# A change to a kernel

A Trainium2 kernel in raw Bass. Each change is traced through the code before it is run; then its result is given, and at the end why.

## The inputs

From the reference program:

~~~python
kernel_name = 'mk_vit_tower_d1_tok_img768_r4_5d4c5c'
~~~

The reference program's inputs, by name, type and shape:

~~~text
x: float32 [16, 3, 112, 112]
L0_tok_conv1_w: float32 [64, 3, 3, 3]
L0_tok_conv1_b: float32 [64]
L0_tok_gn1_g: float32 [64]
L0_tok_gn1_b: float32 [64]
L0_tok_rconv1_w: float32 [64, 64, 3, 3]
L0_tok_rconv1_b: float32 [64]
L0_tok_gn2_g: float32 [64]
L0_tok_gn2_b: float32 [64]
L0_tok_rconv2_w: float32 [64, 64, 3, 3]
L0_tok_rconv2_b: float32 [64]
L0_tok_proj_w: float32 [192, 64, 16, 16]
L0_tok_proj_b: float32 [192]
L0_tok_row_emb: float32 [256, 192]
L0_tok_col_emb: float32 [256, 192]
L0_attn_Wqkv: float32 [192, 576]
L0_attn_bqkv: float32 [576]
L0_attn_Wproj: float32 [192, 192]
L0_attn_bproj: float32 [192]
L0_ffn_gumbel_weights: float32 [3]
L0_ffn_n1l_g: float32 [192]
L0_ffn_n1l_b: float32 [192]
L0_ffn_n1s_g: float32 [192]
L0_ffn_n1s_b: float32 [192]
L0_ffn_w_qkv: float32 [192, 576]
L0_ffn_w_proj: float32 [192, 192]
L0_ffn_b_proj: float32 [192]
L0_ffn_n2l_g: float32 [192]
L0_ffn_n2l_b: float32 [192]
L0_ffn_n2s_g: float32 [192]
L0_ffn_n2s_b: float32 [192]
L0_ffn_w_fc1: float32 [192, 768]
L0_ffn_b_fc1: float32 [768]
L0_ffn_w_fc2: float32 [768, 192]
L0_ffn_b_fc2: float32 [192]
~~~

## The kernel

This version passes the check below. Parts that the changes do not touch are left out, as marked.

~~~python
import concourse.bass as bass
from concourse import mybir
from contextlib import ExitStack
import numpy as np
F32, F16 = mybir.dt.float32, mybir.dt.float16
ALU, ACT = mybir.AluOpType, mybir.ActivationFunctionType
B, C, P, CH, E = 16, 3, 16, 64, 192
HP = 7
ROWS = B * HP
NPAT = ROWS * HP
SL, WD = 9, 18
PAD = SL * WD
HALF = 8 * P
U = 8
Q = 4
UNITS = NPAT // U
GU = 14
GROUPS = UNITS // GU
G = GU * U
FU = E // U
RUN = (U - 1) * PAD + 8 * WD + P
PLANE = (NPAT + 2 * U + 1) * PAD
# ... lines 23 to 25 left out
TR = 55
DENSE = SL * P
NCH = 6
CHN = [22, 22, 21, 21, 21, 21]
CHS = [sum(CHN[:c]) for c in range(NCH)]
WCH = max(CHN)
W1_READY = W_READY = 9
class Chain:
    def __init__(self, eng, sem, base):
        self.eng, self.sem, self.at = eng, sem, base
    def did(self, ins):
        ins.then_inc(self.sem, 1)
# ... lines 38 to 44 stand in the diff
        def sb(name, shape, dt=F32):
            return ctx.enter_context(nc.sbuf_tensor("sb_" + name, shape, dt))
        def sem(name):
            return ctx.enter_context(nc.semaphore(name))
        whi = sb("whi", [128, HALF, E], F16)
        wlo = sb("wlo", [128, 2, WCH, E], F16)
        arena = sb("arena", [128, 2, 2 * G * HALF], F16)
        g2 = arena[:, :, :].rearrange("p b (h g n) -> p b h g n", h=2, g=G)
        f32q = sb("f32q", [128, U * DENSE])
        g1f = f32q[:, 0:U * HALF].rearrange("p (g n) -> p g n", g=U)
        ghl = [sb(f"ghl_{i}", [128, 2, U * PAD], F16) for i in range(2)]
        g2f = sb("g2f", [128, U, HALF])
# ... lines 57 to 67 left out
        gsc = [sb(f"gsc_{s}", [128, w]) for s, w in enumerate(wide)]
        gsh = [sb(f"gsh_{s}", [128, w]) for s, w in enumerate(wide)]
        wid = sb("wid", [128, 2, 3, U])
        eps = sb("eps", [128, 2, U])
# ... lines 72 to 77 stand in the diff
        xhl = b0[0:ROWS, n:n + 12 * 7 * PAD].rearrange("p (q n) -> p q n", q=12)
        n += 12 * 7 * PAD
        fws = b0[:, n:n + 1536].rearrange("p (h t m) -> p h t m", h=2, t=6)
        n += 1536
        tws = b0[:, n:n + 2 * TR].rearrange("p (h m) -> p h m", h=2)
        n += 2 * TR
# ... lines 84 to 86 left out
        wlst = b1[:, 0:HALF * E].rearrange("p (n e) -> p n e", n=HALF)
        stage = [f32q[:, :], b1[:, HALF * E:HALF * E + 2 * U * DENSE].bitcast(F32)]
        wv = wlo[0:TR, :, :, :].rearrange("p a b c -> p (a b c)").bitcast(F32)
        tev = [wv[:, i * U * DENSE:(i + 1) * U * DENSE].rearrange("p (e n) -> p e n", e=U) for i in range(2)]
        wst = whi[:, 0:24, :].rearrange("p a c -> p (a c)").bitcast(F32)
        rst32, fst32 = wst[:, 0:768], wst[:, 768:1536]
        tst32, w1st32 = wst[:, 1536:1536 + TR], wst[0:KC, 1600:1728]
# ... lines 94 to 101 left out
        s_wld, s_xld, s_wprep, s_w1s = sem("weights_loaded"), sem("x_loaded"), sem("weights_prepared"), sem("w1_placed")
        s_cst, s_xvar, s_xstd, s_xz, s_xhl, s_xch = (sem("constants"), sem("x_var"), sem("x_std"), sem("x_zeroed"),
                                               sem("x_split"), sem("x_chain"))
        s_scr, s_zero, s_padz = sem("x_stored"), sem("zero_tile"), sem("pads_zeroed")
        s_wid = sem("parameters_widened")
        s_pld = [sem(f"proj_loaded{i}") for i in range(2)]
        s_psp, s_fold, s_tps = sem("proj_split"), sem("fold_done"), sem("t_done")
        s_whi, s_wlo, s_tev = sem("w_hi"), sem("w_lo_done"), sem("t_evacuated")
        s_ts = [sem(f"t_stored{i}") for i in range(2)]
        s_wst = sem("w_lo_stored")
        s_wch = [sem(f"w_chunk{i}") for i in range(2)]
        s_im = [sem(f"im_loaded{i}") for i in range(2)]
        s_c1, s_rc = sem("conv1_done"), sem("rconv_done")
        s_ms, s_st, s_rd = ([sem(f"{n}{s}") for s in (1, 2)] for n in ("moments", "group_means", "means_read"))
        s_dch, s_pch, s_sh = ([sem(f"{n}{s}") for s in (1, 2)] for n in ("dve_chain", "pool_chain", "affine"))
# ... lines 117 to 122 stand in the diff
            with eng.Fori(0, (GROUPS - 1) // 2) as i:
                group(2 * i + 1, 1, False)
                group(2 * i + 2, 0, False)
        def over_units(eng, g, pair, first):
            pair(g * GU, 0, first)
            with eng.Fori(1, GU // 2) as j:
                pair(g * GU + 2 * j, j, False)
        @block.sync
        def _(sp):
# ... lines 132 to 137 left out
            def load_proj(n, p):
                sp.dma_start(stage[p], a["proj"][:, bass.ds(n * (U * DENSE), U * DENSE)]).then_inc(s_pld[p], 16)
# ... lines 140 to 145 left out
            def fold_io(i, p, last):
                n = 2 * i + p
                if not last:
                    sp.wait_ge(s_psp, 2 * n + 2)
                    load_proj(n + 2, p)
                sp.wait_ge(s_tev, 3 * n + 3)
                sp.dma_start(bass.AP(tensor=ts.tensor, offset=n * (U * TR * DENSE),
                                     ap=[[DENSE, TR], [TR * DENSE, U], [1, DENSE]]),
                             tev[p][:, :, :]).then_inc(s_ts[p], 16)
            with sp.Fori(0, 3) as i:
                for p in range(2):
                    fold_io(i, p, False)
            sp.wait_ge(s_xch, 42)
            for c in range(C):
                sp.dma_start(xs.rearrange("(r w) (c n) -> r c w n", w=7, c=C)[:, c], xt[:, c]).then_inc(s_scr, 16)
            sp.wait_ge(s_xhl, 13)
            for h in range(2):
                sp.dma_start(bass.AP(tensor=scr, offset=h * 6 * PLANE, ap=[[7 * PAD, ROWS], [PLANE, 6], [1, 7 * PAD]]),
                             xhl[:, 6 * h:6 * h + 6, :]).then_inc(s_scr, 16)
            sp.wait_ge(s_zero, 1)
# ... lines 166 to 180 stand in the diff
                                 bass.AP(tensor=scr, offset=u * (U * PAD) + kx,
                                         ap=[[PLANE, 12], [WD, 2], [1, RUN]])).then_inc(s_im[p], 16)
# ... lines 183 to 188 stand in the diff
                             wlod.ap()[:, CHS[c] * E:(CHS[c] + CHN[c]) * E]).then_inc(s_wch[c % 2], 16)
            def group(g, b, first):
                if not first:
                    sp.wait_ge(s_wst, 16)
                for j in range(GU // 2):
                    for p in range(2):
                        u = g * GU + 2 * j + p
                        sp.wait_ge(s_c1, 2 * u + 3)
                        load_im(u + 2, p)
                    if not first and j < NCH:
                        load_chunk(g, j)
# ... lines 200 to 215 stand in the diff
            gp.memset(half_neg[:, :], -0.5).then_inc(s_cst, 1)
            gp.memset(half_pos[:, :], 0.5).then_inc(s_cst, 1)
            gp.memset(eps[:, 0, :], 0.0).then_inc(s_cst, 1)
            gp.memset(eps[:, 1, :], EPS * WS * WS).then_inc(s_cst, 1)
# ... lines 220 to 255 left out
        def _(act):
            def fold_step(i, p, first):
# ... lines 258 to 263 left out
                if not first:
                    act.wait_ge(s_ts[p], 16 * i)
# ... lines 266 to 303 left out
            act.sem_inc(s_g2, 4)
# ... lines 305 to 310 left out
        def _(pe):
# ... lines 312 to 328 left out
            def fold_step(i, p, first):
                n = 2 * i + p
                pe.wait_ge(s_psp, 2 * n + 2)
                for q in range(2):
                    if not first:
                        pe.wait_ge(s_wlo, 2 * (n - 2) + q + 1)
# ... lines 335 to 349 left out
            def conv1(q, p):
                v = im[p][:, :].rearrange("p (g r w) -> p g r w", g=U, r=SL)
                nc.tensor.matmul(c1[q][:, :], w1s[:, :], v[:, q * Q:q * Q + Q, 0:8, 0:P], start=True, stop=True)
                nc.tensor.matmul(c1[q][0:CH, :].rearrange("p (g n) -> p g n", g=Q)[:, :, 0:P], w1s[:, 0:CH],
                                 v[:, q * Q:q * Q + Q, 8, 0:P], start=True, stop=True).then_inc(s_c1, 1)
# ... lines 355 to 367 left out
            def chunk_waits(g, c):
# ... lines 369 to 371 left out
                pe.wait_ge(s_wch[c % 2], 16 * ((NCH // 2) * (g - 1) + c // 2 + 1))
            def emit(u, q, p, g, b, first, im_count, s_idx=None):
# ... lines 374 to 378 left out
                if s_idx is not None and s_idx >= 4:
# ... lines 380 to 382 left out
                    lo, hi = (CHS[c] + (CHN[c] * (part + x)) // 4 for x in range(2))
# ... lines 384 to 387 left out
                if last is not None and part == 3:
                    last.then_inc(s_pj if c == NCH - 1 else s_pc, 1)
                    if c == NCH - 1:
                        pe.sem_inc(s_pc, 1)
# ... lines 392 to 412 left out
            pe.sem_inc(s_c1, 1)
            pe.sem_inc(s_pc, 2)
            pe.sem_inc(s_pj, 1)
            pe.wait_ge(s_w1s, 32)
            pe.wait_ge(s_im[0], 96)
            pe.wait_ge(s_tev, 3 * FU)
            pe.wait_ge(s_wlo, 2 * FU)
# ... lines 420 to 428 left out
            for c in range(NCH):
                chunk_waits(GROUPS, c)
                last = run(project(0, CHS[c], CHS[c] + CHN[c]))
                last.then_inc(s_pj if c == NCH - 1 else s_pc, 1)
        @block.vector
        def _(dve):
# ... lines 435 to 438 left out
            v.tensor_tensor(tst32[:, TR - 1:TR], par[:, 0:1], par[:, 6:7], ALU.add).then_inc(s_wprep, 1)
            dve.wait_ge(s_wprep, 1)
            n = 1
            for src, dst in ((rst32, rws), (fst32, fws), (tst32, tws), (w1st32, w1hl)):
                hi, lo = (dst[:, k].rearrange("p a b -> p (a b)") if len(dst.shape) == 4 else dst[:, k, :] for k in range(2))
                v.tensor_scalar(hi, src, WS, None, ALU.mult).then_inc(s_wprep, 1)
                dve.wait_ge(s_wprep, n + 1)
                v.scalar_tensor_tensor(lo, src, WS, hi, ALU.mult, ALU.subtract).then_inc(s_wprep, 1)
                n += 2
            assert n == W1_READY == W_READY
            def proj_split(i, p, first):
# ... lines 450 to 453 left out
                hi, lo = (ghl[p][:, h, :].rearrange("p (r w) -> p r w", w=WD)[:, :, 1:17] for h in range(2))
                src = stage[p].rearrange("p (r w) -> p r w", w=P)
                v.tensor_scalar(hi, src, WS, None, ALU.mult).then_inc(s_psp, 1)
                dve.wait_ge(s_psp, 2 * n + 1)
                v.scalar_tensor_tensor(lo, src, WS, hi, ALU.mult, ALU.subtract).then_inc(s_psp, 1)
            def w_lo(i, p):
                n = 2 * i + p
                for q in range(2):
                    dve.wait_ge(s_whi, 2 * n + q + 1)
                    sl = bass.ds(n * U + q * Q, Q)
                    v.scalar_tensor_tensor(wlst[:, :, sl].rearrange("p n e -> p e n"),
                                           rc[p][q][:, :].rearrange("p (e n) -> p e n", e=Q), 1.0 / WS,
                                           whi[:, :, sl].rearrange("p n e -> p e n"), ALU.mult,
                                           ALU.subtract).then_inc(s_wlo, 1)
# ... lines 468 to 486 left out
            v.tensor_scalar(xsd[:, 2, :], xsd[:, 1, :], 1e-6, float(P) ** 0.5, ALU.add, ALU.mult).then_inc(s_xvar, 1)
# ... lines 488 to 496 left out
            for q in range(6):
                c, pr = q // 2, q % 2
                src = xt[:, c].rearrange("p w (r k j) -> p w r k j", k=2, j=P)[:, :, :, pr, :]
                dst = [xhl[:, 6 * h + q, :].rearrange("p (w r j) -> p w r j", w=7, r=SL)[:, :, 1:9, 1:17]
                       for h in range(2)]
                v.tensor_copy(dst[0], src).then_inc(s_xhl, 1)
                dve.wait_ge(s_xhl, 2 * q + 2)
                v.tensor_tensor(dst[1], src, dst[0], ALU.subtract).then_inc(s_xhl, 1)
# ... lines 505 to 520 left out
            dve.wait_ge(s_tps, FU)
            dve.wait_ge(s_padz, 3)
            dve.wait_ge(s_scr, 16 * 8)
            v.sem_inc(s_rd[0], 1)
            v.sem_inc(s_rd[1], 1)
            v.sem_inc(s_pjr, 1)
            v.sem_inc(s_sp2, 2)
            def channel_stats(stage_, s, n0, src, at):
                for m in range(Q):
                    v.bn_stats(bn6[s][:, at + m, :], src[:, m * HALF:(m + 1) * HALF]).then_inc(s_dch[stage_], 1)
            def moments(stage_, s, n0):
# ... lines 532 to 538 left out
                v.scalar_tensor_tensor(ms[s][:, 1, :, :], b6[:, :, :, 2], 2.0 / HALF, ms[s][:, 1, :, :], ALU.mult,
                                       ALU.add).then_inc(s_ms[stage_], 1)
            def read_means(stage_, s, n):
                dve.wait_ge(s_st[stage_], n + 1)
                v.tensor_tensor(mst[s][:, :, :], st[:, 0:2 * wide[s]].rearrange("p (a b) -> p a b", a=2),
                                eps[:, :, 0:wide[s]], ALU.add).then_inc(s_rd[stage_], 1)
            def split1(k, q, p):
                dve.wait_ge(s_g1, k + 1)
                src = g1f[:, q * Q:q * Q + Q, :].rearrange("p g (r w) -> p g r w", w=P)
                hi, lo = (ghl[p][:, h, :].rearrange("p (g r w) -> p g r w", g=U, r=SL)[:, q * Q:q * Q + Q, :, 1:17]
# ... lines 549 to 555 left out
                for half, to, at in parts:
                    ins = v.tensor_tensor(lo[half, :, to, :], src[half, :, at, :], hi[half, :, to, :], ALU.subtract)
                ins.then_inc(s_sp1, 1)
            def split2(k, q, buf, slot):
                dve.wait_ge(s_g2, k + 5)
                src = g2f[:, q * Q:q * Q + Q, :]
                hi, lo = (g2[:, buf, h, bass.ds(slot, Q), :] for h in range(2))
                v.tensor_copy(hi, src).then_inc(s_sp2h, 1)
                dve.wait_ge(s_sp2h, k + 1)
                v.tensor_tensor(lo, src, hi, ALU.subtract).then_inc(s_sp2, 1)
            def group(g, b, first):
# ... lines 567 to 588 left out
                def pair(u0, j, first, head):
                    for p in range(2):
                        for q in range(2):
                            if head and p == 1 and q == 1:
                                dve.wait_ge(s_pj, g if not first else 1)
                            slot(u0 + p, q, p, j, head, first)
                pair(g * GU, 0, first, True)
                with dve.Fori(1, GU // 2) as j:
                    pair(g * GU + 2 * j, j, False, False)
            def tokens(g):
                dve.wait_ge(s_pj, g + 2)
                dve.wait_ge(s_emb, 16 * g + 16)
# ... lines 601 to 611 left out
            dve.wait_ge(s_wst, 16)
            with dve.Fori(0, (GROUPS - 1) // 2) as i:
                group(2 * i + 1, 1, False)
                tokens(2 * i)
                group(2 * i + 2, 0, False)
                tokens(2 * i + 1)
            K = 2 * UNITS
            dve.wait_ge(s_rc, K)
            channel_stats(1, N2[1], None, rc[1][1], Q)
            moments(1, N2[1], 10 * (UNITS - 1) + 8)
# ... lines 622 to 627 stand in the diff
NH, HS = 12, 16
HID = 4 * E
HC = E // 2
# ... lines 631 to 637 stand in the diff
        def sem(name):
            return ctx.enter_context(nc.semaphore("t_" + name))
        ident = sb("ident", [128, 128])
        ones = sb("ones", [1, 128])
        khalf = sb("khalf", [128, NT])
# ... lines 643 to 652 stand in the diff
        mrow = sb("mrow", [1, E])
        pjb = sb("pjb", [1, E])
        embt = sb("embt", [128, NT, E])
        xst = sb("xst", [128, NT, C * P * P])
        xsT = [sb(f"xsT{i}", [128, 6, 128]) for i in range(2)]
        h = sb("h", [128, NT, E])
        xn = sb("xn", [128, NT, E])
        x2 = xst[:, :, 0:E]
# ... lines 661 to 664 left out
        xT = sb("xT", [HC, 2, NTOK])
        qkT = big[0:HC, 6144:6144 + 4 * NTOK].rearrange("p (m n) -> p m n", m=4)
        vt = big[:, 10240:10240 + 2 * NT * E].rearrange("p (i j n) -> p i j n", j=HT, n=2 * HS)
        kb = [sb(f"kb{i}", [HC, 2, 2, HT, TI]) for i in range(2)]
# ... lines 669 to 674 left out
        yT = sb("yT", [HC, 2, 128])
        wqkv = [sb(f"wqkv{i}", [HC, 2, 3 * E]) for i in range(2)]
        wpr = [sb(f"wpr{i}", [HC, 2, E]) for i in range(3)]
        qb = sb("qb", [HC, 4])
        vb = sb("vb", [1, E])
        lnp = sb("lnp", [HC, 2, 8])
        w1 = sb("w1", [HC, 2, HID])
        b1 = sb("b1", [128, 6])
        w2 = sb("w2", [128, 6, E])
        w2v = sb("w2v", [128, 3, 6, E])
# ... lines 685 to 700 stand in the diff
        y_p, y_c, yt_p, yt_c, o_p, o_c = (sem("y_psum"), sem("y_done"), sem("yT_psum"), sem("yT_copied"),
                                          sem("o_psum"), sem("o_added"))
        h_p, h_c, m_p, m_c = sem("hid_psum"), sem("hid_gelu"), sem("mlp_psum"), sem("mlp_added")
        block = ctx.enter_context(nc.Block())
# ... lines 705 to 723 stand in the diff
            ld(wpr[1][:, :, :], a["wproj2"].rearrange("(k p) n -> p k n", k=2))
            ld(qb[:, :], a["qkb"])
            ld(vb[:, :], a["vb"])
            ld(lnp[:, :, :], a["lnp"])
            ld(w1[:, :, :], a["w1"].rearrange("(k p) n -> p k n", k=2))
# ... lines 729 to 752 stand in the diff
                nc.gpsimd.tensor_tensor(rs[:, t:t + 1], ve[:, t:t + 1], khalf[:, 0:1], ALU.pow).then_inc(ln_r[n], 1)
            def kblocks(at, t):
                n = at * NT + t
                pool.wait_ge(qk_c, 8 * at + 8)
                if n >= 2:
                    pool.wait_ge(sc_p, n - 1)
                for i in range(2):
                    for k in range(2):
                        src = qkT[:, 2 + k, t * 128 + 64 * i:t * 128 + 64 * i + TI]
                        ins = nc.gpsimd.tensor_tensor(
                            kb[n % 2][:, i, k, :, :], src.unsqueeze(1).broadcast_to((HC, HT, TI)),
                            hmask[:, :].unsqueeze(2).broadcast_to((HC, HT, TI)), ALU.mult)
                ins.then_inc(kb_r, 1)
            for t in range(NT):
                rstd(0, t)
            for at in range(2):
                kblocks(at, 0)
                kblocks(at, 1)
                for t in range(NT + 2):
                    if t + 2 < NT:
                        kblocks(at, t + 2)
                    if 1 <= t <= NT:
                        rstd(1 if at == 0 else 3, t - 1)
                    if at == 0 and t >= 2:
                        rstd(2, t - 2)
        @block.scalar
        def _(act):
            act.wait_ge(d_w, 16 * NW)
            def copy(dst, src, done, **kw):
                nc.scalar.activation(dst, src, ACT.Identity if kw else ACT.Copy, **kw).then_inc(done, 1)
            for k in range(3):
                act.wait_ge(wrt_p, k + 1)
                for j in range(2):
                    copy(wrT[:, 2 * k + j, :], bank[k][:, j * E:(j + 1) * E], wrt_c)
            for t in range(NT):
                for k in range(2):
                    act.wait_ge(xt_p, 2 * t + k + 1)
                    n = (4, 2)[k]
# ... lines 791 to 796 stand in the diff
                    for k in range(2):
                        kw = {}
                        if g is not None:
                            c = g + (0 if t < NT // 2 else 2)
                            kw = dict(scale=lnp[:, k, c:c + 1], bias=lnp[:, k, c + 1:c + 2])
                        copy(xT[:, k, t * 128:(t + 1) * 128], bank[t % 4][0:HC, k * 128:(k + 1) * 128], ln_tc, **kw)
            def attention(at):
                for m in range(4):
                    for hf in range(2):
# ... lines 806 to 808 left out
                        copy(qkT[:, m, 512 * hf:512 * hf + 512], bank[4 + n % 4][0:HC, :], qk_c, **kw)
                for i in range(NT):
                    act.wait_ge(v_p, NT * at + i + 1)
                    src = bank[i % 4][:, 0:2 * E].rearrange("p (a j n) -> p a j n", a=2, j=HT)
                    copy(vt[0:64, 2 * i:2 * i + 2, :, 0:HS], src[0:64, :, :, 0:HS], v_c)
                    for k in range(2):
                        copy(vt[64:128, 2 * i + k, :, HS:2 * HS], src[64:128, 1 - k, :, HS:2 * HS], v_c)
                def exp(t):
                    n = at * NT + t
                    act.wait_ge(sc_r, n + 1)
                    nc.scalar.activation(pr[n % 2][:, :, 0:TI], pr[n % 2][:, :, 0:TI], ACT.Exp).then_inc(ex, 1)
                exp(0)
                exp(1)
                for t in range(NT + 1):
                    n = at * NT + t
                    if t < NT:
                        for k in range(2):
                            act.wait_ge(pt_p, 2 * n + k + 1)
                            m = (4, 2)[k]
                            copy(pT[:, 4 * k:4 * k + m, :], bank[4 + k][:, 0:m * 128].rearrange("p (a b) -> p a b", a=m), pt_c)
                    if t >= 1:
                        act.wait_ge(yt_p, n)
                        copy(yT[:, :, :], bank[7][0:HC, 0:256].rearrange("p (a b) -> p a b", a=2), yt_c)
                    if t + 2 < NT:
                        exp(t + 2)
            act.wait_ge(vz, 1)
# ... lines 835 to 840 left out
            for v in range(4):
                for j in range(6):
# ... lines 843 to 845 left out
                    nc.scalar.activation(hid[v % 2][:, j, :], bank[n % 4][:, :], ACT.Gelu, bias=b1[:, j:j + 1],
                                         scale=1.0).then_inc(h_c, 1)
                    n += 1
        @block.tensor
# ... lines 850 to 856 stand in the diff
                        last = nc.tensor.transpose(bank[k][:, j * E + e * HC:j * E + (e + 1) * HC],
# ... lines 858 to 868 stand in the diff
                    for j in range((4, 2)[k]):
                        m = 4 * k + j
# ... lines 871 to 877 stand in the diff
                    xt(t + 1)
                pe.wait_ge(xt_c, 2 * t + 2)
                if t >= 4:
                    pe.wait_ge(tk_c, t - 3)
                o = bank[4 + t % 4][:, 0:E]
                mm(o, ones[:, :], brow[:, 0, :], start=True, stop=False)
                for m in range(6):
                    last = mm(o, xsT[t % 2][:, m, :], wrT[:, m, :], start=False, stop=(m == 5))
                last.then_inc(tk_p, 1)
            def transposed(n, m):
                for t in range(NT):
# ... lines 889 to 891 left out
                    for k in range(2):
                        last = nc.tensor.transpose(bank[t % 4][0:HC, k * 128:(k + 1) * 128],
                                                   xn[:, t, k * HC:(k + 1) * HC], ident[:, :])
                    last.then_inc(ln_tp, 1)
            def attention(at, n_tc):
# ... lines 897 to 939 left out
                for t in range(NT + 1):
# ... lines 941 to 949 left out
                    if t >= 1:
# ... lines 951 to 953 left out
                        for k in range(2):
                            last = nc.tensor.transpose(bank[7][0:HC, k * 128:(k + 1) * 128], y[:, k * HC:(k + 1) * HC],
                                                       ident[:, :])
# ... lines 957 to 959 left out
                    if t < NT:
                        for j in range(HT):
                            if j % 4 == 0:
                                pe.wait_ge(pt_c, 2 * n + j // 4 + 1)
                            for i in range(2):
                                last = mm(bank[6][64 * i:64 * i + 64, j * 2 * HS:(j + 1) * 2 * HS],
                                          pT[:, j, 64 * i:64 * i + 64], vt[:, 2 * t + i, j, :], start=True, stop=True)
                        last.then_inc(y_p, 1)
                    if t >= 1:
                        pe.wait_ge(yt_c, n)
                        small = at == 1 and t - 1 >= NT // 2
                        wp = wpr[at + small]
                        o = bank[7][:, 256:256 + E]
                        mm(o, ones[:, :], brow[:, 1 + at + small, :], start=True, stop=False)
# ... lines 974 to 982 stand in the diff
            keep = (E, E, E // 2, E // 3)
            def hidden(v):
                for j in range(6):
# ... lines 986 to 988 left out
                    ks = [(k, min(HC, keep[v] - HC * k)) for k in range(2) if keep[v] > HC * k]
                    for x, (k, c) in enumerate(ks):
                        last = mm(bank[n % 4][:, :], w1[0:c, k, j * 128:(j + 1) * 128],
                                  xT[0:c, k, 512 * (v > 0):512 * (v > 0) + 512], start=(x == 0), stop=(x == len(ks) - 1))
                    last.then_inc(h_p, 1)
            def second(v):
                pe.wait_ge(h_c, 6 * v + 6)
                w = keep[v]
                for t in range(4):
                    o = bank[4 + t]
                    if v == 1:
                        pe.wait_ge(m_c, t + 1)
                    if v <= 1:
                        mm(o[:, 0:E], ones[:, :], brow2[:, v, :], start=True, stop=False, skip_group_check=True)
# ... lines 1003 to 1013 left out
        def _(dve):
            v = nc.vector
            count = [0]
            def link(ins):
                count[0] += 1
                ins.then_inc(dch, 1)
                dve.wait_ge(dch, count[0])
            def variance(n, t, x):
                link(v.bn_stats(st6[:, t, :], x[:, t, :]))
                link(v.bn_aggr(mv[:, t, :], st6[:, t, :]))
                v.tensor_scalar(ve[:, t:t + 1], mv[:, t, 1:2], EPS, None, ALU.add).then_inc(ln_v[n], 1)
            def normed(n, t, x, dst):
# ... lines 1026 to 1047 stand in the diff
            for i, c in enumerate((E, E // 2, E // 3)):
                link(v.tensor_scalar(mrow[:, 0:c], mrow[:, 0:c], gw[0:1, i:i + 1], None, ALU.add))
            link(v.tensor_tensor(brow[:, 3, :], brow[:, 2, :], mrow[:, :], ALU.mult))
            link(v.tensor_tensor(brow2[:, 1, :], brow2[:, 0, :], mrow[:, :], ALU.mult))
            link(v.tensor_scalar(wpr[2][:, :, :], wpr[1][:, :, :], gw[0:HC, 0:1], None, ALU.mult))
# ... lines 1053 to 1073 stand in the diff
                    dve.wait_ge(sc_p, n + 1)
                    if n >= 2:
                        dve.wait_ge(pt_p, 2 * (n - 1))
                    p, m = pr[n % 2], mx[n % 2]
                    src = [bank[2 * (n % 2) + k][:, 0:HT * TI].rearrange("p (a b) -> p a b", a=HT) for k in range(2)]
                    heads = [slice(HT * k, HT * k + HT) for k in range(2)]
                    if at == 0:
                        for k in range(2):
                            ins = v.tensor_tensor(p[:, heads[k], 0:TI], src[k],
                                                  causal[:, :].unsqueeze(1).broadcast_to((128, HT, TI)), ALU.add)
                        link(ins)
                        src = [p[:, heads[k], 0:TI] for k in range(2)]
                    for k in range(2):
                        ins = v.tensor_reduce(m[:, heads[k]], src[k], AX.X, ALU.max)
                    link(ins)
                    for k in range(2):
                        ins = v.tensor_tensor(p[:, heads[k], 0:TI], src[k],
                                              m[:, heads[k]].unsqueeze(2).broadcast_to((128, HT, TI)), ALU.subtract)
# ... lines 1092 to 1094 left out
                for t in range(NT + 1):
                    n = at * NT + t
                    if t < NT:
                        dve.wait_ge(ex, n + 1)
                        link(v.tensor_reduce(sm[n % 2][:, :], pr[n % 2][:, :, 0:TI], AX.X, ALU.add))
# ... lines 1100 to 1103 left out
                    if t < NT:
                        dve.wait_ge(y_p, n + 1)
                        dve.wait_ge(dch, count[0])
                        v.tensor_tensor(y[:, :].rearrange("p (a b) -> p a b", a=NH),
                                        bank[6][:, 0:E].rearrange("p (a b) -> p a b", a=NH),
                                        ri[n % 2][:, :].unsqueeze(2).broadcast_to((128, NH, HS)), ALU.mult).then_inc(y_c, 1)
                    if t >= 1:
                        dve.wait_ge(o_p, n)
                        v.tensor_tensor(x[:, t - 1, :], x[:, t - 1, :], bank[7][:, 256:256 + E], ALU.add).then_inc(o_c, 1)
                        dve.wait_ge(o_c, n)
                        norms(at, t - 1)
            def norms(at, t):
                if at == 0:
                    if t < NT:
                        variance(1, t, h)
                    if 1 <= t <= NT:
                        normed(1, t - 1, h, x2)
                        dve.wait_ge(ln_x[1], t)
                        variance(2, t - 1, x2)
                    if t >= 2:
                        normed(2, t - 2, x2, xn)
                else:
                    if t < NT:
                        variance(3, t, x2)
                    if 1 <= t <= NT:
                        normed(3, t - 1, x2, xn)
                        ins = v.tensor_tensor(h[:, t - 1, :], h[:, t - 1, :], x2[:, t - 1, :], ALU.add)
                        if t == NT:
                            link(ins)
# ... lines 1133 to 1137 left out
            for half in range(2):
                for t in range(4):
                    dve.wait_ge(m_p, t + 1 if half == 0 else 12 + t + 1)
                    n = 4 * half + t
                    v.tensor_tensor(h[:, n, :], h[:, n, :], bank[4 + t][:, 0:E], ALU.add).then_inc(m_c, 1)
def build_program(nc, a, out):
# ... lines 1144 to 1151 stand in the diff
    o["x"] = inp["x"].reshape(B, C, HP, P, HP, P).transpose(1, 0, 2, 4, 3, 5).reshape(C, ROWS, HP, P * P)
    names = ("conv1_b", "gn1_g", "gn1_b", "rconv1_b", "gn2_g", "gn2_b", "rconv2_b")
    o["params"] = np.stack([np.concatenate([tokp[n], tokp[n]]) for n in names], 1)
    r1 = tokp["rconv1_w"].transpose(1, 2, 3, 0)
    r2 = tokp["rconv2_w"].transpose(0, 2, 3, 1)
    rb, fb = np.zeros((2, CH, 2, 3, 2, CH), r1.dtype), np.zeros((2, CH, 2, 3, 2, CH), r1.dtype)
    for slot, hin, hout, ky in ((0, 0, 1, 0), (0, 1, 0, 0), (0, 1, 1, 1), (1, 0, 0, 1), (1, 0, 1, 2), (1, 1, 0, 2)):
        rb[hin, :, slot, :, hout] = r1[:, ky]
        fb[hin, :, slot, :, hout] = r2[:, 2 - ky, ::-1]
    o["rbands"], o["fbands"] = rb.reshape(128, 768), fb.reshape(128, 768)
    w1 = tokp["conv1_w"]
    tb = np.zeros((2, CH, TR), w1.dtype)
    for half in range(2):
        tb[half, :, 27 * half:27 * half + 27] = w1.reshape(CH, 27)
    o["tband"] = tb.reshape(128, TR)
    wb = np.zeros((KC, 2, CH), w1.dtype)
    for kx in range(3):
        for c in range(C):
            for dy in range(4):
                par, up = dy % 2, dy // 2
                rows = [kx * 24 + (6 * k + 2 * c + par) * 2 + up for k in range(2)] + [KA + kx * 12 + (2 * c + par) * 2 + up]
                for half in range(2):
                    if 0 <= dy - half <= 2:
                        wb[rows, half] = w1[:, c, dy - half, kx]
# ... lines 1176 to 1188 left out
    at = []
# ... lines 1190 to 1193 left out
    pos = np.zeros((2, 64, 2, E), tokp["row_emb"].dtype)
# ... lines 1195 to 1227 left out
~~~

## The check

Each version is built for the chip and then run in the instruction-level simulator with its race detector on. The run must end, and the outputs must be finite and agree with the reference within bounds. A version can fail by a data race, a semaphore race, a deadlock, NaN or inf, wrong values, a read of memory that it has not written, or a refusal by the build. The simulator fills memory that was never written with NaN and refuses most reads of bytes that still belong to an earlier tile.

## Change 1, to the kernel above

~~~diff
--- before.py
+++ after.py
@@ -38,7 +38,7 @@
         self.at = self.at + 1
     def wait(self):
         self.eng.wait_ge(self.sem, self.at)
-def build_front(nc, a, emb, xs, ts):
+def build_front(nc, a, emb, xs, ts, wrd):
     scr = nc.dram_tensor("x_planes", (12, PLANE), F16)
     wlod = nc.dram_tensor("w_lo", (128, HALF * E), F16)
     with ExitStack() as ctx:
@@ -72,6 +72,13 @@
         half_neg = sb("half_neg", [128, U])
         half_pos = sb("half_pos", [128, 21])
         tok = sb("tok", [G, E])
+        COL = TR // C * DENSE
+        b1f = arena[0:E // 2, 1, :].bitcast(F32)
+        tc_ = [b1f[:, i * 2 * COL:(i + 1) * 2 * COL].rearrange("p (e t n) -> p e t n", e=2, n=DENSE) for i in range(2)]
+        n = 4 * COL
+        wr = b1f[:, n:n + 2 * (C * P * P + 1)].rearrange("p (e n) -> p e n", e=2)
+        n += 2 * (C * P * P + 1)
+        tbias = b1f[:, n:n + 2 * DENSE].rearrange("p (e n) -> p e n", e=2)
         b0, b1 = arena[:, 0, :], arena[:, 1, :]
         n = 2 * C * 7 * 256
         xt = b0[0:ROWS, 0:n].bitcast(F32).rearrange("p (c w n) -> p c w n", c=C, w=7)
@@ -117,6 +124,7 @@
         s_g1, s_sp1h, s_sp1 = sem("gelu1_done"), sem("split1_hi"), sem("split1_done")
         s_g2, s_sp2h, s_sp2 = sem("gelu2_done"), sem("split2_hi"), sem("split2_done")
         s_pc, s_pj, s_pjr, s_emb = sem("chunk_used"), sem("projected"), sem("tokens_out"), sem("emb_stored")
+        s_tc, s_tcd, s_wz, s_wr = sem("fold_colour"), sem("colour_summed"), sem("wr_zeroed"), sem("wr_stored")
         block = ctx.enter_context(nc.Block())
         def over_groups(eng, group):
             group(0, 0, True)
@@ -166,15 +174,6 @@
             for n, k in ((NPAT, U), (NPAT + U, U), (NPAT + 2 * U, 1)):
                 sp.dma_start(bass.AP(tensor=scr, offset=n * PAD, ap=[[PLANE, 12], [1, k * PAD]]),
                              zt[:, 0:k * PAD]).then_inc(s_scr, 16)
-            with sp.Fori(3, FU // 2 - 1) as i:
-                for p in range(2):
-                    fold_io(i, p, False)
-            for p in range(2):
-                fold_io(FU // 2 - 1, p, True)
-            sp.wait_ge(s_wlo, 2 * FU)
-            sp.dma_start(wlod.ap(), b1[:, 0:HALF * E]).then_inc(s_wst, 16)
-            sp.wait_ge(s_scr, 16 * 8)
-            sp.sem_inc(s_emb, 16)
             def load_im(u, p):
                 for kx in range(3):
                     sp.dma_start(im[p][24 * kx:24 * kx + 24, 0:RUN],
@@ -183,6 +182,17 @@
                     sp.dma_start(im[p][KA + 12 * kx:KA + 12 * kx + 12, 0:RUN],
                                  bass.AP(tensor=scr, offset=u * (U * PAD) + kx,
                                          ap=[[PLANE, 6], [WD, 2], [1, RUN]])).then_inc(s_im[p], 16)
+            with sp.Fori(3, FU // 2 - 1) as i:
+                for p in range(2):
+                    fold_io(i, p, False)
+            sp.wait_ge(s_scr, 16 * 8)
+            load_im(0, 0)
+            load_im(1, 1)
+            for p in range(2):
+                fold_io(FU // 2 - 1, p, True)
+            sp.wait_ge(s_wlo, 2 * FU)
+            sp.dma_start(wlod.ap(), b1[:, 0:HALF * E]).then_inc(s_wst, 16)
+            sp.sem_inc(s_emb, 16)
             def load_chunk(g, c):
                 sp.wait_ge(s_pc, (g - 1) * NCH + c + 1)
                 sp.dma_start(wlo[:, c % 2, 0:CHN[c], :].rearrange("p n e -> p (n e)"),
@@ -200,16 +210,32 @@
                 if not first:
                     sp.wait_ge(s_pjr, g + 1)
                     sp.dma_start(emb[bass.ds((g - 1) * G, G), :], tok[:, :]).then_inc(s_emb, 16)
-            load_im(0, 0)
-            load_im(1, 1)
             over_groups(sp, group)
-            for c in range(NCH):
+            def load_colour(c):
+                for e in range(2):
+                    for half in range(2):
+                        n = 27 * half + 9 * c
+                        sp.dma_start(tc_[c % 2][:, e, 9 * half:9 * half + 9, :].rearrange("p t n -> p (t n)"),
+                                     ts[e * (E // 2):(e + 1) * (E // 2), n:n + 9, :].rearrange("e t n -> e (t n)")
+                                     ).then_inc(s_tc, 16)
+            sp.wait_ge(s_ts[0], 16 * (FU // 2))
+            sp.wait_ge(s_ts[1], 16 * (FU // 2))
+            load_chunk(GROUPS, 0)
+            load_chunk(GROUPS, 1)
+            for e in range(2):
+                sp.dma_start(tbias[:, e, :], ts[e * (E // 2):(e + 1) * (E // 2), TR - 1, :]).then_inc(s_tc, 16)
+            load_colour(0)
+            load_colour(1)
+            for c in range(2, NCH):
                 load_chunk(GROUPS, c)
+            sp.wait_ge(s_tcd, 1)
+            load_colour(2)
+            sp.wait_ge(s_tcd, C)
+            sp.dma_start(wrd.rearrange("(e p) n -> p e n", e=2), wr).then_inc(s_wr, 16)
             sp.wait_ge(s_pjr, GROUPS + 1)
             sp.dma_start(emb[(GROUPS - 1) * G:NPAT, :], tok[:, :]).then_inc(s_emb, 16)
             sp.wait_ge(s_emb, 16 * GROUPS + 16)
-            sp.wait_ge(s_ts[0], 16 * (FU // 2))
-            sp.wait_ge(s_ts[1], 16 * (FU // 2))
+            sp.wait_ge(s_wr, 16)
         @block.gpsimd
         def _(pool):
             gp = nc.gpsimd
@@ -622,6 +648,29 @@
             read_means(1, N2[1], UNITS - 1)
             for k in (K - 3, K - 2, K - 1):
                 split2(k, k % 2, 0, (2 * GU + k - K) * Q)
+            dve.wait_ge(s_pj, GROUPS)
+            v.memset(wr, 0.0).then_inc(s_wz, 1)
+            n = 1
+            for c in range(C):
+                dve.wait_ge(s_tc, 16 * (2 + 4 * (c + 1)))
+                for ky in range(3):
+                    for kx in range(3):
+                        for py in range(2):
+                            d = py - ky + 1
+                            half, off = (0, (d + 1) // 2) if d % 2 else (1, d // 2)
+                            lo, hi = max(0, kx - 1), min(P, P + kx - 1)
+                            for e in range(2):
+                                T = tc_[c % 2][:, e].rearrange("p t (s x) -> p t s x", x=P)
+                                o = wr[:, e, c * P * P:(c + 1) * P * P].rearrange("p (r k x) -> p r k x", k=2, x=P)
+                                o = o[:, :, py, lo:hi]
+                                dve.wait_ge(s_wz, max(1, n - 1))
+                                v.tensor_tensor(o, o, T[:, 9 * half + 3 * ky + kx, off:off + 8, lo - kx + 1:hi - kx + 1],
+                                                ALU.add).then_inc(s_wz, 1)
+                                n += 1
+                if c == 0:
+                    v.tensor_reduce(wr[:, :, C * P * P:], tbias[:, :, :].unsqueeze(2), mybir.AxisListType.X, ALU.add)
+                dve.wait_ge(s_wz, n)
+                v.sem_inc(s_tcd, 1)
             tokens(GROUPS - 1)
 NT = 8
 TI = HP * HP
@@ -631,7 +680,7 @@
 HT = NH // 2
 NTOK = NT * 128
 LOWEST = float(np.finfo(np.float32).min)
-def build_tail(nc, a, emb, xs, ts, out):
+def build_tail(nc, a, emb, xs, wrd, out):
     with ExitStack() as ctx:
         def sb(name, shape, dt=F32):
             return ctx.enter_context(nc.sbuf_tensor("tl_" + name, shape, dt))
@@ -643,10 +692,8 @@
         hmask = sb("hmask", [HC, HT])
         causal = sb("causal", [128, TI])
         pos = sb("pos", [128, 2, E])
-        big = sb("big", [128, 2 * TR * 144])
-        tl = big[0:HC, :].rearrange("p (e t n) -> p e t n", e=2, t=TR)
-        wr = sb("wr", [HC, 2, C * P * P])
-        wrb = sb("wrb", [HC, 2])
+        big = sb("big", [128, 10240 + 2 * NT * E])
+        wr = sb("wr", [HC, 2, C * P * P + 1])
         wrT = sb("wrT", [128, 6, E])
         brow = sb("brow", [1, 5, E])
         brow2 = sb("brow2", [1, 2, E])
@@ -685,16 +732,17 @@
         gw = sb("gw", [128, 3])
         hid = [big[:, i * 3072:(i + 1) * 3072].rearrange("p (j n) -> p j n", j=6) for i in range(2)]
         bank = [ctx.enter_context(nc.psum_tensor(f"bank{i}", [128, 512], F32)) for i in range(8)]
-        d_w, d_tl, d_x, d_out = sem("weights"), sem("tl"), sem("tokens"), sem("out")
+        d_w, d_wb, d_tl, d_out = sem("weights"), sem("weights_of_branches"), sem("residual_weights"), sem("out")
+        d_x = [sem(f"tokens{k}") for k in range(NT // 2)]
         zer = sem("zeroed")
         dch, pch = sem("dve_chain"), sem("pool_chain")
         wprep = sem("wprep")
-        wrs, wrt_p, wrt_c = sem("wr_sum"), sem("wrT_psum"), sem("wrT_copied")
+        wrt_p, wrt_c = sem("wrT_psum"), sem("wrT_copied")
         AX = mybir.AxisListType
         xt_p, xt_c, tk_p, tk_c = sem("xT_psum"), sem("xT_copied"), sem("tok_psum"), sem("tok_done")
         ln_v, ln_r, ln_x = ([sem(f"{n}{k}") for k in range(4)] for n in ("ln_var", "ln_rstd", "ln_x"))
         ln_tp, ln_tc = sem("ln_t_psum"), sem("ln_t_copied")
-        vz = sem("values_zeroed")
+        vz, prp = sem("values_zeroed"), sem("gated_weights")
         qk_p, qk_c, v_p, v_c = sem("qk_psum"), sem("qk_copied"), sem("v_psum"), sem("v_copied")
         kb_r, sc_p, sc_r, ex, pt_p, pt_c = (sem("kblocks"), sem("scores"), sem("scores_shifted"), sem("exp"),
                                            sem("pT_psum"), sem("pT_copied"))
@@ -705,19 +753,28 @@
         @block.sync
         def _(sp):
             def ld(dst, src):
-                sp.dma_start(dst, src).then_inc(d_w, 16)
-            for e in range(2):
-                sp.dma_start(tl[:, e], ts[e * HC:(e + 1) * HC]).then_inc(d_tl, 16)
-            sp.wait_ge(zer, 6)
-            for i in range(2):
-                sl = slice(64 * i, 64 * i + TI)
-                sp.dma_start(xst[sl, :, :], xs.rearrange("(t i n) e -> i n t e", i=2, n=TI)[i]).then_inc(d_x, 16)
-                sp.dma_start(embt[sl, :, :], emb.rearrange("(t i n) e -> i n t e", i=2, n=TI)[i]).then_inc(d_x, 16)
+                sp.dma_start(dst, src).then_inc(done, 16)
+            done = d_w
+            sp.dma_start(wr[:, :, :], wrd.rearrange("(e p) n -> p e n", e=2)).then_inc(d_tl, 16)
             ld(ident[:, :], a["ident"])
+            ld(pos[:, :, :], a["pos"])
+            ld(pjb[:, :], a["proj_b"])
+            ld(brow[:, 1:3, :], a["brow"])
+            ld(brow2[:, 0, :], a["b2"])
+            for k in range(NT // 2):
+                for i in range(2):
+                    for dst, src in ((xst, xs), (embt, emb)):
+                        width = src.shape[1]
+                        n = 2 - (k == NT // 2 - 1 and i == 1)
+                        sp.dma_start(dst[64 * i:64 * i + 64, 2 * k:2 * k + n, :],
+                                     bass.AP(tensor=src.tensor, offset=(4 * k + i) * TI * width,
+                                             ap=[[width, 64], [2 * TI * width, n], [1, width]])).then_inc(d_x[k], 16)
+            for dst, src in ((xst, xs), (embt, emb)):
+                sp.dma_start(dst[64:64 + TI, NT - 1, :], src[NPAT - TI:NPAT, :]).then_inc(d_x[NT // 2 - 1], 16)
+                sp.dma_start(dst[64 + TI:128, NT - 1, :], src[0:64 - TI, :]).then_inc(d_x[NT // 2 - 1], 16)
+            done = d_wb
             ld(hmask[:, :], a["hmask"])
             ld(causal[:, :], a["causal"])
-            ld(pos[:, :, :], a["pos"])
-            ld(pjb[:, :], a["proj_b"])
             ld(wqkv[0][:, :, :], a["wqkv1"].rearrange("(k p) n -> p k n", k=2))
             ld(wqkv[1][:, :, :], a["wqkv2"].rearrange("(k p) n -> p k n", k=2))
             ld(wpr[0][:, :, :], a["wproj1"].rearrange("(k p) n -> p k n", k=2))
@@ -729,24 +786,19 @@
             ld(b1[:, :], a["b1"])
             ld(w2[:, :, :], a["w2"].rearrange("(k p) n -> p k n", p=128))
             ld(gw[:, :], a["gw"])
-            ld(brow[:, 1:3, :], a["brow"])
-            ld(brow2[:, 0, :], a["b2"])
             for t in range(NT):
                 sp.wait_ge(m_c, t + 1)
                 for i in range(2):
                     sp.dma_start(out[2 * t + i], h[64 * i:64 * i + TI, t, :]).then_inc(d_out, 16)
             sp.wait_ge(d_out, 16 * 2 * NT)
-        NW = 18
+        NW, NWB = 5, 13
         @block.gpsimd
         def _(pool):
-            nc.gpsimd.memset(xst[:, :, :], 0.0).then_inc(zer, 1)
-            nc.gpsimd.memset(embt[:, :, :], 0.0).then_inc(zer, 1)
             nc.gpsimd.memset(khalf[:, :], -0.5).then_inc(zer, 1)
             nc.gpsimd.memset(ones[:, :], 1.0).then_inc(zer, 1)
             for i in range(2):
                 nc.gpsimd.memset(pr[i][:, :, :], 0.0).then_inc(zer, 1)
-            pool.wait_ge(zer, 6)
-            pool.wait_ge(wrs, 1)
+            pool.wait_ge(zer, 4)
             nc.gpsimd.memset(vt[:, :, :, :], 0.0).then_inc(vz, 1)
             def rstd(n, t):
                 pool.wait_ge(ln_v[n], t + 1)
@@ -791,6 +843,7 @@
                     if t >= 2 and k == 0:
                         act.wait_ge(tk_p, t - 1)
                     copy(xsT[t % 2][:, 4 * k:4 * k + n, :], bank[2 * (t % 2) + k][:, 0:n * 128].rearrange("p (a b) -> p a b", b=128), xt_c)
+            act.wait_ge(d_wb, 16 * NWB)
             def transposed(n, g=None):
                 for t in range(NT):
                     act.wait_ge(ln_tp, n * NT + t + 1)
@@ -850,7 +903,7 @@
         def _(pe):
             mm = nc.tensor.matmul
             pe.wait_ge(d_w, 16 * NW)
-            pe.wait_ge(wrs, 1)
+            pe.wait_ge(d_tl, 16)
             for k in range(3):
                 for j in range(2):
                     for e in range(2):
@@ -858,11 +911,13 @@
                                                    wr[:, e, (2 * k + j) * 128:(2 * k + j + 1) * 128], ident[0:HC, 0:HC])
                 last.then_inc(wrt_p, 1)
             for e in range(2):
-                last = nc.tensor.transpose(bank[3][0:1, e * HC:(e + 1) * HC], wrb[:, e:e + 1], ident[0:HC, 0:HC])
+                last = nc.tensor.transpose(bank[3][0:1, e * HC:(e + 1) * HC], wr[:, e, C * P * P:], ident[0:HC, 0:HC])
             last.then_inc(wrt_p, 1)
             pe.wait_ge(wrt_c, 6)
             pe.wait_ge(wprep, 1)
             def xt(t):
+                if t % 2 == 0:
+                    pe.wait_ge(d_x[t // 2], 64 + 64 * (t == NT - 2))
                 for k in range(2):
                     if t >= 2:
                         pe.wait_ge(xt_c, 2 * (t - 2) + k + 1)
@@ -871,7 +926,6 @@
                         last = nc.tensor.transpose(bank[2 * (t % 2) + k][:, j * 128:(j + 1) * 128],
                                                    xst[:, t, m * 128:(m + 1) * 128], ident[:, :])
                     last.then_inc(xt_p, 1)
-            pe.wait_ge(d_x, 64)
             xt(0)
             for t in range(NT):
                 if t + 1 < NT:
@@ -974,9 +1028,11 @@
                         for k in range(2):
                             last = mm(o, yT[:, k, :], wp[:, k, :], start=False, stop=(k == 1))
                         last.then_inc(o_p, 1)
+            pe.wait_ge(d_wb, 16 * NWB)
             transposed(0, 0)
             attention(0, 2 * NT)
             transposed(1, 2)
+            pe.wait_ge(prp, 1)
             attention(1, 4 * NT)
             transposed(2, 3)
             pe.wait_ge(ln_tc, 6 * NT)
@@ -1026,22 +1082,26 @@
                 dve.wait_ge(ln_r[n], t + 1)
                 v.tensor_scalar(dst[:, t, :], x[:, t, :], mv[:, t, 0:1], rs[:, t:t + 1], ALU.subtract,
                                 ALU.mult).then_inc(ln_x[n], 1)
-            link(v.memset(wr[:, :, :], 0.0))
-            dve.wait_ge(d_tl, 32)
-            for e in range(2):
-                T = tl[:, e].rearrange("p t (s x) -> p t s x", x=P)
-                W = wr[:, e, :].rearrange("p (c r k x) -> p c r k x", c=C, k=2, x=P)
-                for ky in range(3):
-                    for kx in range(3):
-                        for py in range(2):
-                            d = py - ky + 1
-                            half, off = (0, (d + 1) // 2) if d % 2 else (1, d // 2)
-                            lo, hi = max(0, kx - 1), min(P, P + kx - 1)
-                            row = 27 * half + 3 * ky + kx
-                            o = W[:, :, :, py, lo:hi]
-                            link(v.tensor_tensor(o, o, T[:, row:row + 19:9, off:off + 8, lo - kx + 1:hi - kx + 1], ALU.add))
-            v.tensor_reduce(wrb[:, :], tl[:, :, TR - 1, :], AX.X, ALU.add).then_inc(wrs, 1)
             dve.wait_ge(d_w, 16 * NW)
+            dve.wait_ge(wrt_p, 4)
+            v.tensor_tensor(brow[:, 0, :], bank[3][0:1, 0:E], pjb[:, :], ALU.add).then_inc(wprep, 1)
+            def token(t):
+                dve.wait_ge(tk_p, t + 1)
+                v.tensor_tensor(h[:, t, :], bank[4 + t % 4][:, 0:E], embt[:, t, :], ALU.add).then_inc(tk_c, 1)
+                dve.wait_ge(tk_c, t + 1)
+                variance(0, t, h)
+                if t >= 1:
+                    normed(0, t - 1, h, xn)
+            dve.wait_ge(zer, 4)
+            for k in range(NT // 2):
+                dve.wait_ge(d_x[k], 64 + 64 * (k == NT // 2 - 1))
+                tiles = embt[:, 2 * k:2 * k + 2, :]
+                for m in range(2):
+                    link(v.tensor_tensor(tiles, tiles, pos[:, m, :].unsqueeze(1).broadcast_to((128, 2, E)), ALU.add))
+                for t in (2 * k, 2 * k + 1):
+                    token(t)
+            normed(0, NT - 1, h, xn)
+            dve.wait_ge(d_wb, 16 * NWB)
             for i in range(3):
                 v.tensor_scalar(w2v[:, i, :, :], w2[:, :, :], gw[:, i:i + 1], None, ALU.mult)
             link(v.memset(mrow[:, :], 0.0))
@@ -1053,21 +1113,7 @@
             for i, c in ((1, HC), (2, E // 3)):
                 link(v.scalar_tensor_tensor(wpr[2][0:c, 0, 0:c], wpr[1][0:c, 0, 0:c], gw[0:c, i:i + 1],
                                             wpr[2][0:c, 0, 0:c], ALU.mult, ALU.add))
-            dve.wait_ge(wrt_p, 4)
-            v.tensor_tensor(brow[:, 0, :], bank[3][0:1, 0:E], pjb[:, :], ALU.add).then_inc(wprep, 1)
-            dve.wait_ge(d_x, 64)
-            dve.wait_ge(zer, 6)
-            for k in range(2):
-                link(v.tensor_tensor(embt[:, :, :], embt[:, :, :], pos[:, k, :].unsqueeze(1).broadcast_to((128, NT, E)),
-                                     ALU.add))
-            for t in range(NT):
-                dve.wait_ge(tk_p, t + 1)
-                v.tensor_tensor(h[:, t, :], bank[4 + t % 4][:, 0:E], embt[:, t, :], ALU.add).then_inc(tk_c, 1)
-                dve.wait_ge(tk_c, t + 1)
-                variance(0, t, h)
-                if t >= 1:
-                    normed(0, t - 1, h, xn)
-            normed(0, NT - 1, h, xn)
+            v.sem_inc(prp, 1)
             def attention(at, x):
                 def soft(t):
                     n = at * NT + t
@@ -1144,8 +1190,9 @@
     emb = nc.dram_tensor("scratch_emb", (NPAT, E), F32).ap()
     xs = nc.dram_tensor("scratch_x", (NPAT, C * P * P), F32).ap()
     ts = nc.dram_tensor("scratch_fold", (E, TR, SL * P), F32).ap()
-    build_front(nc, a, emb, xs, ts)
-    build_tail(nc, a, emb, xs, ts, out)
+    wrd = nc.dram_tensor("scratch_residual", (E, C * P * P + 1), F32).ap()
+    build_front(nc, a, emb, xs, ts, wrd)
+    build_tail(nc, a, emb, xs, wrd, out)
 def layout(inp):
     o = {}
     tokp = {k[7:]: v for k, v in inp.items() if k.startswith("L0_tok_")}
~~~

### Trace

1. Hunks, in order.
- `build_front` gains `wrd`.
- `tc_`, `wr`, `tbias` become fp32 views of arena half 1, partitions 0–95.
- `s_tc, s_tcd, s_wz, s_wr` are added.
- On sp, `load_im(0,0)` and `load_im(1,1)` move before the last two `fold_io`, and the `s_scr` wait moves with them.
- After `over_groups`, sp loads two chunks, `tbias`, colours 0 and 1, the remaining chunks, colour 2, then stores `wr` into `wrd`.
- DVE sums the colours before the last `tokens`.
- The tail loses `tl`, `wrb`, `wrs` and the zeroing of `xst`/`embt`.
- It loads `wr` from `wrd`, splits weights into `d_w` and `d_wb`, splits tokens into `d_x[k]`, reorders the DVE work and adds `prp`.

2. Do the new arena views fit? `COL` = 18*144 = 2592. Two `tc_` buffers take 4*2592 = 10368 words, `wr` takes 2*769 = 1538, `tbias` takes 288, in all 12194. G = 112, so one arena half is 2*112*128 = 28672 fp16 = 14336 words. They fit and do not overlap one another. It is existing space, so the front does not grow here.

3. Is arena half 1 still read by a projection when colour 0 lands? NPAT = 784, UNITS = 98, GROUPS = 7, so the last group is 6 with buffer 0, and buffer 1 holds group 5. `load_chunk(7, 1)` waits `s_pc` ≥ 36+2 = 38, which is the initial 2 plus 36 chunks of groups 0–5. The colour DMAs follow that wait on sp. The 38th count is the `pe.sem_inc(s_pc,1)` after the last chunk of group 5. The Trainium skill's PSUM page warns that a sequencer increment is not a completion signal. Whether a wait on PE precedes it is in lines 388–391, partly printed: only `last.then_inc(s_pj ...)` and then `pe.sem_inc`. This stays a question about PE's drain. For DVE, `dve.wait_ge(s_pj, GROUPS)` needs 7 = 1 initial + 6 completed projections, attached to matmuls, so the memset of `wr` is ordered.

4. Now `s_tc`, the new load semaphore. The increments are these:
- two `tbias` DMAs, 32 in all;
- `load_colour(0)`: 2 e × 2 halves = 4 DMAs, 64;
- `load_colour(1)`: 4 DMAs, 64;
- later `load_colour(2)`: 64.
All go to the single `s_tc`.

sp runs
`load_colour(0)`
`load_colour(1)`
with no wait between them, so ten DMAs, worth 160, are in flight on one semaphore.

5. DVE first trip, c = 0: `dve.wait_ge(s_tc, 16 * (2 + 4 * (c + 1)))` is 16*6 = 96. Can increments other than those of `tbias` and colour 0 meet it? Colour 1's four DMAs can contribute up to 64. With `tbias` at 32 and colour 1 at 64 the sum is 96 with colour 0 wholly outstanding. Even an interleaving in which one engine of colour 0 lags satisfies it.

Does anything order them? They share the sp queue, but the Trainium skill's DMA page says that completion is not FIFO per issuing engine, and that two DMAs in flight on one semaphore let a wait pass before the earlier one has fully landed; it asks for one semaphore per in-flight slot. Nothing closes this question. The DVE would then read `tc_[0]` while the DMA still writes it.

6. Middle trip, c = 1: the wait is 16*10 = 160. `load_colour(2)` is issued after `sp.wait_ge(s_tcd, 1)`, which DVE raises before it waits for 160. Colour 2's increments can therefore fill in for colour 1's missing ones, so this wait is ambiguous too. Last trip, c = 2: 16*14 = 224 is the whole total, 2+12 DMAs, so it is exact.

7. Contrast within the printed code. `s_pld`, `s_ts`, `s_wch` and `s_im` are each split by parity; for `s_pld`, `s_wch` and `s_im` the next load on a slot is held behind a consumer. `s_scr` is waited at its total, 16*8, from 3+2+3 DMAs. The new `s_tc` has two slots, `tc_[0]` and `tc_[1]`, under one count with partial thresholds.

8. DVE arithmetic. `max(1, n - 1)`: the first add waits 1 (the memset); n = 2 is e = 1 and also waits 1; n = 3 is e = 0 again and waits 2, which the first add brought. The chain holds. Each o is [96, 8, w], as is T with `off:off + 8`, off ≤ 1 and nine rows. The `tensor_reduce` carries no increment; the later adds on DVE's FIFO queue are waited on in c = 1 and 2 before `s_tcd` reaches 3 and `wr` is stored. Colour 2 overwrites `tc_[0]` after `s_tcd` ≥ 1, which follows all of colour 0's adds.

9. Is there a deadlock at the front's end? Chunks 2..5 of load wait on `s_pc`, driven by PE's final projection, which needs neither the colour loads nor the DVE sums. `tokens(6)` comes after the DVE sums, and the sums need colour loads that precede the `s_pjr` wait. No cycle appears. The early `load_im` follows `s_scr` ≥ 128. Whether lines left out also write `im` is not shown, so the order against this load is not settled here.

10. Tail counts. `d_w`: ident, pos, pjb, brow, brow2 = 5 = NW. `d_wb`: hmask, causal, two wqkv, two wpr, qb, vb, lnp, w1, b1, w2, gw = 13 = NWB. `d_x[k]`: four DMAs = 64 for k = 0..2; k = 3 has 4+4 = 128, as both waits say. Each is a total, unlike `s_tc`.

11. Tail rows. The widest token read starts at 14*49 = 686 and ends at 750, below 784. Partitions 64..112 of tile 7 take rows 735..783 and 113..127 take rows 0..14, so `xst` and `embt` are fully written without the memsets. `zer` now counts 4, as the waits say. `wr[:, e, C * P * P:]` is [96, 1], fit for the transpose. `prp` precedes attention 1's use of `wpr[2]` and `brow[:, 3]`.

12. Weighing. The `s_tc` wait at 96 has 160 worth of unordered increments able to meet it, and the wait at 160 has 224. That exists on every schedule as an ambiguous wait; a stale read of `tc_[0]` follows only on some schedules. The `pe.sem_inc` question of step 3 is weaker. The forecast is a semaphore race on `s_tc`, with the data race on `tc_` as its consequence.

Verdict before the run: it fails with a semaphore race (chance of passing: 13 in 100).

### Result

The version failed with a semaphore race.

~~~text
SemaphoreRace: DVE (I-8485) waits for semaphore $153 fold_colour >= 96, which can be met by SP (I-1102) (incremented it to 16), SP (I-1103) (incremented it to 32), SP (I-1104) (incremented it to 48), SP (I-1105) (incremented it to 64), SP (I-1106) (incremented it to 80), SP (I-1107) (incremented it to 96) and also by SP (I-1106) (incremented it to 80), SP (I-1107) (incremented it to 96), SP (I-1108) (incremented it to 112), SP (I-1109) (incremented it to 128), SP (I-1110) (incremented it to 144), SP (I-1111) (incremented it to 160): on hardware the wait may pass after either.
~~~

## Trying a fix

Steps 4 and 5 found it: DVE's `fold_colour >= 96` counts I-1102 to I-1107, but I-1106 to I-1111 also meet it, and colour 1 alone is I-1108 to I-1111. A semaphore per `tc_` slot makes each wait exact. Separately, PE's `ones` lost its ordering behind `zer`, so PE needs that wait.

~~~diff
--- before.py
+++ after.py
@@ -125,5 +125,6 @@
         s_g2, s_sp2h, s_sp2 = sem("gelu2_done"), sem("split2_hi"), sem("split2_done")
         s_pc, s_pj, s_pjr, s_emb = sem("chunk_used"), sem("projected"), sem("tokens_out"), sem("emb_stored")
-        s_tc, s_tcd, s_wz, s_wr = sem("fold_colour"), sem("colour_summed"), sem("wr_zeroed"), sem("wr_stored")
+        s_tc = [sem(f"fold_colour{i}") for i in range(2)]
+        s_tcd, s_wz, s_wr = sem("colour_summed"), sem("wr_zeroed"), sem("wr_stored")
         block = ctx.enter_context(nc.Block())
         def over_groups(eng, group):
@@ -218,5 +219,5 @@
                         sp.dma_start(tc_[c % 2][:, e, 9 * half:9 * half + 9, :].rearrange("p t n -> p (t n)"),
                                      ts[e * (E // 2):(e + 1) * (E // 2), n:n + 9, :].rearrange("e t n -> e (t n)")
-                                     ).then_inc(s_tc, 16)
+                                     ).then_inc(s_tc[c % 2], 16)
             sp.wait_ge(s_ts[0], 16 * (FU // 2))
             sp.wait_ge(s_ts[1], 16 * (FU // 2))
@@ -224,5 +225,5 @@
             load_chunk(GROUPS, 1)
             for e in range(2):
-                sp.dma_start(tbias[:, e, :], ts[e * (E // 2):(e + 1) * (E // 2), TR - 1, :]).then_inc(s_tc, 16)
+                sp.dma_start(tbias[:, e, :], ts[e * (E // 2):(e + 1) * (E // 2), TR - 1, :]).then_inc(s_tc[0], 16)
             load_colour(0)
             load_colour(1)
@@ -653,5 +654,5 @@
             n = 1
             for c in range(C):
-                dve.wait_ge(s_tc, 16 * (2 + 4 * (c + 1)))
+                dve.wait_ge(s_tc[c % 2], 16 * (4 * (c // 2 + 1) + 2 * (1 - c % 2)))
                 for ky in range(3):
                     for kx in range(3):
@@ -905,4 +906,5 @@
             pe.wait_ge(d_w, 16 * NW)
             pe.wait_ge(d_tl, 16)
+            pe.wait_ge(zer, 4)
             for k in range(3):
                 for j in range(2):
~~~

Slot 0 is waited at 96 (two bias and four colour 0 DMAs) and at 160 after colour 2, which sp issues only behind `s_tcd`; slot 1 is waited at 64, its total. One more semaphore is taken. PE's wait for `zer` at 4 is Pool's total and cannot deadlock. The early `load_im` against left-out lines, and faults further into the reordered tail, are what remains at risk, so a pass is likelier than not. Chance of passing: 74 in 100.

The patched version passed the check.

The run confirms that the patched version passes; it was not run on a chip. The patch cures the fault: each `s_tc[c % 2]` threshold, 96, 64 and 160, equals all that can have been issued on its semaphore by then. All ten loads may still overlap. Colour 0's adds still wait for the bias too, as the change had it. No run tested the `zer` hunk alone, so its need is argued from the code, not proven.

## Why change 1 failed

The rule that decides the case: an increment that a wait did not count is safe when it is ordered after the wait, or after the increments that the wait counted. Colour 1's are ordered after neither. The Trainium skill's DMA page supplies the ground: completion is not FIFO per issuing engine, and each in-flight slot needs its own semaphore.

Before the change the tail loaded both halves of the fold under `d_tl` and waited for 32, their total, before any add, so no partial threshold existed.

On a chip. A chip would be harmed too: that page reports stale data from this pattern on trn2.

The trace in hindsight. The forecast was right. Steps 4 and 5 decided it. One side claim is false: step 3 calls lines 388–391 partly printed, but all four are printed, and no wait stands in them between `last.then_inc` and `pe.sem_inc(s_pc, 1)`.

Step 3's doubt has a likely answer elsewhere. At the end of group 6 sp waits for `s_pjr` at 7, and DVE's `tokens(5)` begins with a wait for `s_pj` at 7, which the matmuls of group 5's projection raise. Only the initial `v.sem_inc(s_pjr, 1)` is printed; the later increments of `s_pjr` are in left-out lines, so this is likely rather than shown.

Step 11 has a gap: it checks that `zer` counts 4, but not the wait removed with the zeroing. sp formerly waited for `zer` before the `d_x` loads and PE waited for `d_x`, which ordered the memset of `ones` before PE's `mm(o, ones[:, :], ...)`. In the failing version DVE raises `wprep` before its own `zer` wait, so no printed wait orders them: likely a data race, though no run showed it. The patched version adds `pe.wait_ge(zer, 4)`.

Step 9 rests partly on left-out lines.

To carry over. When DMA loads share one semaphore, check for each wait that every increment it does not count is ordered after the wait or after the increments it counts. When a wait is removed, list the other engines that it ordered indirectly.
